# Limiting how many row gathers the GpSimd queue keeps in flight in the DLRM tower kernel

A Trainium2 kernel in raw Bass, reviewed for correctness before it was run.

## The reference

~~~python
import numpy as np
import jax
import jax.numpy as jnp
def _softmax(x, axis=-1):
    return jax.nn.softmax(x, axis=axis)
def _gelu(x):
    return jax.nn.gelu(x, approximate=True)
def _silu(x):
    return jax.nn.silu(x)
def _sigmoid(x):
    return jax.nn.sigmoid(x)
def _layernorm(x, axis=-1, eps=1e-05):
    m = jnp.mean(x, axis=axis, keepdims=True)
    v = jnp.var(x, axis=axis, keepdims=True)
    return (x - m) / jnp.sqrt(v + eps)
def _scatter_add(tgt, idx, src, axis=0):
    return tgt.at[idx].add(src)
def _segment_sum(src, seg, n):
    return jax.ops.segment_sum(src, seg, n)
kernel_name = 'mk_dlrm_tower_d1_rec_r8_547c8e'
def setup_inputs(seed: int=0):
    np.random.seed(seed)
    _w = jnp.asarray
    def _rec_inputs():
        import jax
        import jax.numpy as jnp
        _tk = jax.random.key(seed)
        ids = jnp.stack([jax.random.randint(jax.random.fold_in(_tk, 200 + f), (512,), 0, v, jnp.int32) for f, v in enumerate([125000, 1000, 1000, 12500, 1000, 12500, 12500, 12500, 1250, 12500, 12500, 12500, 1250, 1250, 12500, 1250, 1000, 1000, 1000, 1250, 1000, 1000, 1250, 1250, 1000, 1000])], axis=1)
        tbl_0 = 0.05 * jax.random.normal(jax.random.fold_in(_tk, 500 + 0), (125000, 128), jnp.float32)
        tbl_1 = 0.05 * jax.random.normal(jax.random.fold_in(_tk, 500 + 1), (1000, 128), jnp.float32)
        tbl_2 = 0.05 * jax.random.normal(jax.random.fold_in(_tk, 500 + 2), (1000, 128), jnp.float32)
        tbl_3 = 0.05 * jax.random.normal(jax.random.fold_in(_tk, 500 + 3), (12500, 128), jnp.float32)
        tbl_4 = 0.05 * jax.random.normal(jax.random.fold_in(_tk, 500 + 4), (1000, 128), jnp.float32)
        tbl_5 = 0.05 * jax.random.normal(jax.random.fold_in(_tk, 500 + 5), (12500, 128), jnp.float32)
        tbl_6 = 0.05 * jax.random.normal(jax.random.fold_in(_tk, 500 + 6), (12500, 128), jnp.float32)
        tbl_7 = 0.05 * jax.random.normal(jax.random.fold_in(_tk, 500 + 7), (12500, 128), jnp.float32)
        tbl_8 = 0.05 * jax.random.normal(jax.random.fold_in(_tk, 500 + 8), (1250, 128), jnp.float32)
        tbl_9 = 0.05 * jax.random.normal(jax.random.fold_in(_tk, 500 + 9), (12500, 128), jnp.float32)
        tbl_10 = 0.05 * jax.random.normal(jax.random.fold_in(_tk, 500 + 10), (12500, 128), jnp.float32)
        tbl_11 = 0.05 * jax.random.normal(jax.random.fold_in(_tk, 500 + 11), (12500, 128), jnp.float32)
        tbl_12 = 0.05 * jax.random.normal(jax.random.fold_in(_tk, 500 + 12), (1250, 128), jnp.float32)
        tbl_13 = 0.05 * jax.random.normal(jax.random.fold_in(_tk, 500 + 13), (1250, 128), jnp.float32)
        tbl_14 = 0.05 * jax.random.normal(jax.random.fold_in(_tk, 500 + 14), (12500, 128), jnp.float32)
        tbl_15 = 0.05 * jax.random.normal(jax.random.fold_in(_tk, 500 + 15), (1250, 128), jnp.float32)
        tbl_16 = 0.05 * jax.random.normal(jax.random.fold_in(_tk, 500 + 16), (1000, 128), jnp.float32)
        tbl_17 = 0.05 * jax.random.normal(jax.random.fold_in(_tk, 500 + 17), (1000, 128), jnp.float32)
        tbl_18 = 0.05 * jax.random.normal(jax.random.fold_in(_tk, 500 + 18), (1000, 128), jnp.float32)
        tbl_19 = 0.05 * jax.random.normal(jax.random.fold_in(_tk, 500 + 19), (1250, 128), jnp.float32)
        tbl_20 = 0.05 * jax.random.normal(jax.random.fold_in(_tk, 500 + 20), (1000, 128), jnp.float32)
        tbl_21 = 0.05 * jax.random.normal(jax.random.fold_in(_tk, 500 + 21), (1000, 128), jnp.float32)
        tbl_22 = 0.05 * jax.random.normal(jax.random.fold_in(_tk, 500 + 22), (1250, 128), jnp.float32)
        tbl_23 = 0.05 * jax.random.normal(jax.random.fold_in(_tk, 500 + 23), (1250, 128), jnp.float32)
        tbl_24 = 0.05 * jax.random.normal(jax.random.fold_in(_tk, 500 + 24), (1000, 128), jnp.float32)
        tbl_25 = 0.05 * jax.random.normal(jax.random.fold_in(_tk, 500 + 25), (1000, 128), jnp.float32)
        _rk = jax.random.fold_in(_tk, 7)
        r_bottom_output = -0.000520686 + 1.00062 * jax.random.normal(jax.random.fold_in(_rk, 101), (512, 128), jnp.float32)
        W_top1 = 0.0456912 * jax.random.normal(jax.random.fold_in(_tk, 801), (479, 512), jnp.float32)
        W_top2 = 0.0441942 * jax.random.normal(jax.random.fold_in(_tk, 802), (512, 256), jnp.float32)
        W_top3 = 0.0625 * jax.random.normal(jax.random.fold_in(_tk, 803), (256, 1), jnp.float32)
        b_top1 = jnp.zeros((512,), jnp.float32)
        b_top2 = jnp.zeros((256,), jnp.float32)
        return (r_bottom_output, ids, tbl_0, tbl_1, tbl_2, tbl_3, tbl_4, tbl_5, tbl_6, tbl_7, tbl_8, tbl_9, tbl_10, tbl_11, tbl_12, tbl_13, tbl_14, tbl_15, tbl_16, tbl_17, tbl_18, tbl_19, tbl_20, tbl_21, tbl_22, tbl_23, tbl_24, tbl_25, W_top1, b_top1, W_top2, b_top2, W_top3)
    r_bottom_output, ids, tbl_0, tbl_1, tbl_2, tbl_3, tbl_4, tbl_5, tbl_6, tbl_7, tbl_8, tbl_9, tbl_10, tbl_11, tbl_12, tbl_13, tbl_14, tbl_15, tbl_16, tbl_17, tbl_18, tbl_19, tbl_20, tbl_21, tbl_22, tbl_23, tbl_24, tbl_25, W_top1, b_top1, W_top2, b_top2, W_top3 = _rec_inputs()
    def _L0_rec_setup():
        import jax, jax.numpy as jnp
        import numpy as np
        NUM_FEATURES = 27
        _TRIU_I, _TRIU_J = np.triu_indices(NUM_FEATURES, k=1)
        key = jax.random.key(seed)
        k1, k2 = jax.random.split(key)
        bottom_output = jax.random.normal(k1, (2048, 128), dtype=jnp.float32)
        embeddings = jax.random.normal(k2, (2048, 26, 128), dtype=jnp.float32)
        return {'bottom_output': bottom_output, 'embeddings': embeddings}
    _L0_rec_all = _L0_rec_setup()
    _L0_rec_in = {k: v for k, v in _L0_rec_all.items() if k in ()}
    del _L0_rec_all
    return {'r_bottom_output': r_bottom_output, 'ids': ids, 'tbl_0': tbl_0, 'tbl_1': tbl_1, 'tbl_2': tbl_2, 'tbl_3': tbl_3, 'tbl_4': tbl_4, 'tbl_5': tbl_5, 'tbl_6': tbl_6, 'tbl_7': tbl_7, 'tbl_8': tbl_8, 'tbl_9': tbl_9, 'tbl_10': tbl_10, 'tbl_11': tbl_11, 'tbl_12': tbl_12, 'tbl_13': tbl_13, 'tbl_14': tbl_14, 'tbl_15': tbl_15, 'tbl_16': tbl_16, 'tbl_17': tbl_17, 'tbl_18': tbl_18, 'tbl_19': tbl_19, 'tbl_20': tbl_20, 'tbl_21': tbl_21, 'tbl_22': tbl_22, 'tbl_23': tbl_23, 'tbl_24': tbl_24, 'tbl_25': tbl_25, 'W_top1': W_top1, 'b_top1': b_top1, 'W_top2': W_top2, 'b_top2': b_top2, 'W_top3': W_top3}
def reference(r_bottom_output, ids, tbl_0, tbl_1, tbl_2, tbl_3, tbl_4, tbl_5, tbl_6, tbl_7, tbl_8, tbl_9, tbl_10, tbl_11, tbl_12, tbl_13, tbl_14, tbl_15, tbl_16, tbl_17, tbl_18, tbl_19, tbl_20, tbl_21, tbl_22, tbl_23, tbl_24, tbl_25, W_top1, b_top1, W_top2, b_top2, W_top3):
    import jax
    import jax.numpy as jnp
    def _L0_rec_ref(bottom_output, embeddings):
        import jax, jax.numpy as jnp
        import numpy as np
        NUM_FEATURES = 27
        _TRIU_I, _TRIU_J = np.triu_indices(NUM_FEATURES, k=1)
        all_emb = jnp.concatenate([bottom_output[:, None, :], embeddings], axis=1)
        gram = jnp.einsum('bfd,bgd->bfg', all_emb, all_emb)
        return gram[:, _TRIU_I, _TRIU_J]
    e = jnp.stack([tbl_0[ids[:, 0]], tbl_1[ids[:, 1]], tbl_2[ids[:, 2]], tbl_3[ids[:, 3]], tbl_4[ids[:, 4]], tbl_5[ids[:, 5]], tbl_6[ids[:, 6]], tbl_7[ids[:, 7]], tbl_8[ids[:, 8]], tbl_9[ids[:, 9]], tbl_10[ids[:, 10]], tbl_11[ids[:, 11]], tbl_12[ids[:, 12]], tbl_13[ids[:, 13]], tbl_14[ids[:, 14]], tbl_15[ids[:, 15]], tbl_16[ids[:, 16]], tbl_17[ids[:, 17]], tbl_18[ids[:, 18]], tbl_19[ids[:, 19]], tbl_20[ids[:, 20]], tbl_21[ids[:, 21]], tbl_22[ids[:, 22]], tbl_23[ids[:, 23]], tbl_24[ids[:, 24]], tbl_25[ids[:, 25]]], axis=1)
    z = _L0_rec_ref(r_bottom_output, e)
    z = z.reshape(z.shape[0], -1)
    h = jnp.concatenate([z, r_bottom_output], axis=1)
    h = jnp.maximum(h @ W_top1 + b_top1, 0.0)
    h = jnp.maximum(h @ W_top2 + b_top2, 0.0)
    y = h @ W_top3
    return y
_drawn_inputs = setup_inputs
def setup_inputs(seed=0):
    import zlib
    import numpy as np
    out = dict(_drawn_inputs(seed))
    spreads = {'b_top1': (0.0, 0.1), 'b_top2': (0.0, 0.1)}
    factors = {}
    for name, (base, spread) in spreads.items():
        noise = np.random.default_rng([zlib.crc32(name.encode()), seed]).standard_normal(out[name].shape)
        drawn = base * np.exp(spread * noise) if base else spread * noise
        out[name] = jnp.asarray(drawn.astype(out[name].dtype))
    for name, factor in factors.items():
        out[name] = (out[name] * factor).astype(out[name].dtype)
    return out
~~~

## The kernel before

This version passed the check below.

~~~python
from contextlib import ExitStack
import concourse.bass as bass
from concourse import mybir
F32 = mybir.dt.float32
F32R = mybir.dt.float32r
I32 = mybir.dt.int32
ALU = mybir.AluOpType
ACT = mybir.ActivationFunctionType
B = 512
D = 128
TABLES = 26
NF = TABLES + 1
LANES = 128
TILES = B // LANES
Q = 4
QP = 32
U = LANES // Q
LOOKED_UP = [1, 2, 4, 16, 17, 18, 20, 21, 24, 25]
NL = len(LOOKED_UP)
GATHERED = [i for i in range(TABLES) if i not in LOOKED_UP]
NG = len(GATHERED)
SLOTS = [0] + [i + 1 for i in GATHERED + LOOKED_UP]
GROUP = 4
GROUPS = [range(a, min(a + GROUP, NG + 1)) for a in range(1, NG + 1, GROUP)]
TURNS = len(GROUPS)
ROWS = 1000
KP = 125
KC = ROWS // KP
HALF = KC // 2
SPREAD = 112
DELTAS = NF // 2
ZG = 9
ZC = NF // ZG
ZK = ZG * DELTAS
H1, H2 = 512, 256
M1, M2 = H1 // 128, H2 // 128
UNIT = 16
UNITS = U // UNIT
BANKS = 4
WARM_UP = 14
OH_RING = 4
HL_RING = 2
RAW_RING = 3
ROW_RING = 3
BY_DVE = HALF - 1
def slot_of(j):
    return 1 + NG + j
def work_order():
    order = []
    behind = {1: (0, 0), 2: (0, 1), 3: (0, 2), 4: (0, 3), 5: (1, 0), 6: (1, 1), 7: (1, 2), 8: (1, 3), 9: (2, 0)}
    order += [("compare", 0, 0)]
    for j in range(NL):
        if j + 1 < NL:
            order.append(("compare", j + 1, 0))
        order.append(("look", j, 0))
        if j in behind:
            order.append(("turn", *behind[j]))
    order += [("gram", 0, 0), ("gram", 0, 1), ("turn", 2, 1), ("gram", 1, 0), ("pairs", 0, 0),
              ("gram", 1, 1), ("l1", 0, 0), ("l1", 0, 1), ("turn", 2, 2), ("l2", 0, 0), ("l2", 0, 1),
              ("pairs", 1, 0), ("turn", 2, 3), ("l3", 0, 0), ("l1", 1, 0), ("gram", 2, 0), ("gram", 2, 1),
              ("l1", 1, 1), ("turn", 3, 0), ("pairs", 2, 0), ("l2", 1, 0), ("l2", 1, 1), ("turn", 3, 1),
              ("l1", 2, 0), ("l1", 2, 1), ("l3", 1, 0), ("turn", 3, 2), ("l2", 2, 0), ("l2", 2, 1),
              ("turn", 3, 3), ("gram", 3, 0), ("gram", 3, 1), ("l3", 2, 0), ("pairs", 3, 0),
              ("l1", 3, 0), ("l1", 3, 1), ("l2", 3, 0), ("l2", 3, 1), ("l3", 3, 0)]
    return order
ORDER = work_order()
USES = [use for use in ORDER if use[0] not in ("compare", "gram")]
def bank(step, i, part=0):
    return USES.index((step, i, part)) % BANKS
def turn_count(t, g):
    return TURNS * t + g + 1
def tower(nc, bottom, ids, ids_t, tables, w1, b1, w2, b2, w3, out):
    ctx = ExitStack()
    with ctx:
        def sb(name, shape, dt=F32):
            return ctx.enter_context(nc.sbuf_tensor(name, shape, dt))
        def sem(name):
            return ctx.enter_context(nc.semaphore(name))
        ids_sb = sb("ids_sb", [128, TILES * TABLES], I32)
        bot = sb("bot", [128, B])
        rows = sb("rows", [128, ROW_RING, NG, D])
        emb = sb("emb", [128, TILES, LANES, QP])
        gram = sb("gram", [128, 2, NF, U])
        pairs = sb("pairs", [128, NF - 1 + DELTAS, QP])
        z = sb("z", [128, NF * DELTAS])
        zt = sb("zt", [ZK, 2, ZC, LANES])
        h1 = sb("h1", [128, 2, M1, LANES])
        h2 = sb("h2", [128, 2, M2, LANES])
        y = sb("y", [1, B])
        raw = sb("raw", [KP, RAW_RING, KC * D])
        hi = sb("hi", [KP, HL_RING, KC * D], F32R)
        lo = sb("lo", [KP, HL_RING, KC * D], F32R)
        idt_i = sb("idt_i", [NL, B], I32)
        idt = sb("idt", [NL, B], F32R)
        pick_row = sb("pick_row", [NL, NL, 128], F32R)
        far = sb("far", [KP, 2, B])
        onehot = sb("onehot", [KP, OH_RING, HALF, B], F32R)
        row_i = sb("row_i", [KP, KC], I32)
        row_f = sb("row_f", [KP, KC])
        neg_row = sb("neg_row", [KP, KC])
        ident = sb("ident", [128, 128])
        w1z = sb("w1z", [ZK, ZC, H1])
        w1b = sb("w1b", [128, H1])
        w2_sb = sb("w2_sb", [128, M1, H2])
        w3_sb = sb("w3_sb", [128, M2])
        b1_sb = sb("b1_sb", [128, M1])
        b2_sb = sb("b2_sb", [128, M2])
        ring = ctx.enter_context(nc.psum_tensor("ring", [128, BANKS, 512], F32))
        gps = ctx.enter_context(nc.psum_tensor("gps", [128, 2 * UNITS, 512], F32))
        ids_in = sem("ids_in")
        bot_in = sem("bot_in")
        w_in = sem("w_in")
        first_raw_in = sem("first_raw_in")
        raw_in = [sem(f"raw_in{k}") for k in range(RAW_RING)]
        idt_in = sem("idt_in")
        rows_in = [[sem(f"rows_in{t}_{g}") for g in range(TURNS)] for t in range(TILES)]
        out_done = sem("out_done")
        ident_set = sem("ident_set")
        ones_set = sem("ones_set")
        pad_set = sem("pad_set")
        row_set = sem("row_set")
        row_ready = sem("row_ready")
        hi_ready = sem("hi_ready")
        lo_ready = sem("lo_ready")
        idt_ready = sem("idt_ready")
        pick_ready = sem("pick_ready")
        ids_spread = sem("ids_spread")
        far_ready = sem("far_ready")
        oh_dve = sem("oh_dve")
        oh_act = sem("oh_act")
        oh_used = sem("oh_used")
        turned = sem("turned")
        emb_look = sem("emb_look")
        emb_bot = sem("emb_bot")
        emb_turned = sem("emb_turned")
        gram_done = sem("gram_done")
        cut_act = sem("cut_act")
        cut_dve = sem("cut_dve")
        pairs_ready = sem("pairs_ready")
        z_ready = sem("z_ready")
        pairs_done = sem("pairs_done")
        zt_ready = sem("zt_ready")
        l1_done = sem("l1_done")
        h1_act = sem("h1_act")
        h1_dve = sem("h1_dve")
        l2_done = sem("l2_done")
        h2_act = sem("h2_act")
        h2_dve = sem("h2_dve")
        l3_done = sem("l3_done")
        y_ready = sem("y_ready")
        block = ctx.enter_context(nc.Block())
        @block.sync
        def _(sp):
            def load_rows(j, c0, c1, landed):
                table = tables[LOOKED_UP[j]].rearrange("(p k) d -> p (k d)", k=KC)
                for p0, p1 in ((0, SPREAD), (SPREAD, KP)):
                    sp.dma_start(raw[p0:p1, j % RAW_RING, c0 * D:c1 * D],
                                 table[p0:p1, c0 * D:c1 * D]).then_inc(landed, 16)
            sp.dma_start(idt_i[:], ids_t).then_inc(idt_in, 16)
            load_rows(0, 0, HALF, first_raw_in)
            load_rows(0, HALF, KC, raw_in[0])
            for j in range(1, NL):
                if j >= RAW_RING:
                    sp.wait_ge(lo_ready, 2 * (j - RAW_RING + 1))
                load_rows(j, 0, KC, raw_in[j % RAW_RING])
                if j == NL // 2:
                    sp.dma_start(bot[:], bottom).then_inc(bot_in, 16)
            sp.dma_start(w1z[:], w1[0:ZC * ZK, :].rearrange("(c k) n -> k c n", c=ZC)).then_inc(w_in, 16)
            sp.dma_start(w1b[:], w1[ZC * ZK:, :]).then_inc(w_in, 16)
            sp.dma_start(w2_sb[:], w2.rearrange("(c k) n -> k c n", c=M1)).then_inc(w_in, 16)
            sp.dma_start(w3_sb[:], w3).then_inc(w_in, 16)
            sp.dma_start(b1_sb[:], b1).then_inc(w_in, 16)
            sp.dma_start(b2_sb[:], b2).then_inc(w_in, 16)
            for t in range(TILES):
                sp.wait_ge(y_ready, t + 1)
                sp.dma_start(out[t * LANES:(t + 1) * LANES, :].rearrange("b o -> o b"),
                             y[:, t * LANES:(t + 1) * LANES]).then_inc(out_done, 16)
            sp.wait_ge(out_done, 16 * TILES)
        @block.gpsimd
        def _(pool):
            nc.gpsimd.iota(row_i[:], pattern=[[1, KC]], base=0, channel_multiplier=KC).then_inc(row_set, 1)
            pool.wait_ge(ones_set, 1)
            nc.gpsimd.affine_select(out=ident[:], in_=ident[:], compare_op=ALU.is_equal, fill=0.0, base=0,
                                    pattern=[[-1, 128]], channel_multiplier=1).then_inc(ident_set, 1)
            pool.wait_ge(ids_in, 16)
            for t in range(TILES):
                for g, slots in enumerate(GROUPS):
                    if t >= ROW_RING:
                        pool.wait_ge(turned, turn_count(t - ROW_RING, g))
                    for slot in slots:
                        table = GATHERED[slot - 1]
                        col = t * TABLES + table
                        nc.gpsimd.indirect_dma_start(
                            out=rows[:, t % ROW_RING, slot - 1, :], out_offset=None, in_=tables[table],
                            in_offset=bass.IndirectOffsetOnAxis(ap=ids_sb[:, col:col + 1], axis=0),
                        ).then_inc(rows_in[t][g], 16)
        @block.scalar
        def _(act):
            def split(j):
                if j >= HL_RING:
                    act.wait_ge(oh_used, 2 * (j - HL_RING + 1))
                if j == 0:
                    act.wait_ge(first_raw_in, 32)
                    nc.scalar.copy(hi[:, 0, 0:HALF * D], raw[:, 0, 0:HALF * D]).then_inc(hi_ready, 1)
                    act.wait_ge(raw_in[0], 32)
                    nc.scalar.copy(hi[:, 0, HALF * D:], raw[:, 0, HALF * D:]).then_inc(hi_ready, 1)
                    return
                act.wait_ge(raw_in[j % RAW_RING], 32 * (j // RAW_RING + 1))
                nc.scalar.copy(hi[:, j % HL_RING, :], raw[:, j % RAW_RING, :]).then_inc(hi_ready, 2)
            act.dma_start(ids_sb[:], ids).then_inc(ids_in, 16)
            for step, t, part in ORDER:
                if step == "compare":
                    act.wait_ge(ids_spread, 2 * t + 2)
                    if t == 0:
                        act.wait_ge(row_ready, 2)
                    for half in range(2):
                        c = half * HALF + BY_DVE
                        if t:
                            act.wait_ge(oh_act, 2 * (t - 1) + half + 1)
                        nc.scalar.activation(far[:, half, :], gps[0:KP, 2 + t % 2, :], ACT.Abs,
                                             bias=neg_row[:, c:c + 1]).then_inc(far_ready, 1)
                    for half in range(2):
                        n = 2 * t + half
                        act.wait_ge(far_ready, n + 1)
                        if n >= OH_RING:
                            act.wait_ge(oh_used, n - OH_RING + 1)
                        nc.scalar.activation(onehot[:, n % OH_RING, BY_DVE, :], far[:, half, :], ACT.Relu,
                                             bias=1.0, scale=-1.0).then_inc(oh_act, 1)
                    if t < HL_RING:
                        split(t)
                elif step == "look":
                    act.wait_ge(oh_used, 2 * (t + 1))
                    nc.scalar.copy(emb[:, :, :, slot_of(t)],
                                   ring[:, bank(step, t), :].rearrange("d (t p) -> d t p", t=TILES)
                                   ).then_inc(emb_look, 1)
                    if t + HL_RING < NL:
                        split(t + HL_RING)
                    if t == NL - 2:
                        act.wait_ge(bot_in, 16)
                        nc.scalar.copy(emb[:, :, :, 0].rearrange("d t (u q) -> d t q u", q=Q),
                                       bot[:].rearrange("d (t q u) -> d t q u", t=TILES, q=Q)).then_inc(emb_bot, 1)
                elif step == "turn":
                    act.wait_ge(turned, turn_count(t, part))
                    b = bank(step, t, part)
                    slots = GROUPS[part]
                    n = len(slots)
                    nc.scalar.copy(emb[:, t, :, slots[0]:slots[0] + n],
                                   ring[:, b, 0:n * LANES].rearrange("d (p f) -> d p f", f=n)
                                   ).then_inc(emb_turned, 1)
                elif step == "gram":
                    if part == 1:
                        continue
                    if t >= 2:
                        act.wait_ge(pairs_ready, 2 * (t - 1))
                    act.wait_ge(gram_done, t * UNITS + 1)
                    nc.scalar.copy(gram[:, t % 2, :, 0:UNIT].rearrange("p g u -> p u g"),
                                   gps[:, t % 2 * UNITS, 0:UNIT * NF].rearrange("p (u g) -> p u g", g=NF)
                                   ).then_inc(cut_act, 1)
                elif step == "pairs":
                    if t >= 2:
                        act.wait_ge(l1_done, 2 * (t - 1))
                    act.wait_ge(pairs_done, t + 1)
                    b = bank(step, t)
                    nc.scalar.copy(zt[:, t % 2, :, :], ring[0:ZK, b, 0:ZC * LANES].rearrange("k (c p) -> k c p", c=ZC)
                                   ).then_inc(zt_ready, 1)
                elif step == "l1":
                    if t == 0:
                        act.wait_ge(w_in, 16 * 6)
                    if t >= 2:
                        act.wait_ge(l2_done, M2 * (t - 1))
                    if part == 0:
                        continue
                    b = bank(step, t, 1)
                    act.wait_ge(l1_done, 2 * t + 2)
                    for n in range(M1 // 2):
                        m = M1 // 2 + n
                        nc.scalar.activation(h1[:, t % 2, m, :], ring[:, b, n * LANES:(n + 1) * LANES], ACT.Relu,
                                             bias=b1_sb[:, m:m + 1]).then_inc(h1_act, 1)
                elif step == "l2":
                    if t >= 2:
                        act.wait_ge(l3_done, t - 1)
                    if part == 1:
                        continue
                    b = bank(step, t, 0)
                    act.wait_ge(l2_done, M2 * t + 1)
                    nc.scalar.activation(h2[:, t % 2, 0, :], ring[:, b, 0:LANES], ACT.Relu,
                                         bias=b2_sb[:, 0:1]).then_inc(h2_act, 1)
                elif step == "l3":
                    b = bank(step, t)
                    act.wait_ge(l3_done, t + 1)
                    nc.scalar.copy(y[0:1, t * LANES:(t + 1) * LANES], ring[0:1, b, 0:LANES]).then_inc(y_ready, 1)
        @block.vector
        def _(dve):
            nc.vector.memset(ident[:], 1.0).then_inc(ones_set, 1)
            dve.wait_ge(row_set, 1)
            nc.vector.tensor_copy(row_f[:], row_i[:]).then_inc(row_ready, 1)
            nc.vector.tensor_scalar(neg_row[:], row_i[:], -1.0, None, ALU.mult).then_inc(row_ready, 1)
            dve.wait_ge(ident_set, 1)
            nc.vector.tensor_copy(pick_row[:], ident[0:NL, 0:NL].unsqueeze(2).broadcast_to([NL, NL, 128])
                                  ).then_inc(pick_ready, 1)
            nc.vector.memset(emb[:, :, :, NF:QP], 0.0).then_inc(pad_set, 1)
            dve.wait_ge(idt_in, 16)
            nc.vector.tensor_copy(idt[:], idt_i[:]).then_inc(idt_ready, 1)
            dve.wait_ge(row_ready, 2)
            for step, t, part in ORDER:
                if step == "compare":
                    dve.wait_ge(ids_spread, 2 * t + 1)
                    for half in range(2):
                        n = 2 * t + half
                        if n >= OH_RING:
                            dve.wait_ge(oh_used, n - OH_RING + 1)
                        for k in range(BY_DVE):
                            c = half * HALF + k
                            ins = nc.vector.tensor_scalar(onehot[:, n % OH_RING, k, :], gps[0:KP, t % 2, :],
                                                          row_f[:, c:c + 1], None, ALU.is_equal)
                        ins.then_inc(oh_dve, 1)
                        if half == 0 or t == 0:
                            start, end = (half * HALF * D, (half + 1) * HALF * D) if t == 0 else (0, KC * D)
                            dve.wait_ge(hi_ready, 2 * t + (half + 1 if t == 0 else 2))
                            if t >= HL_RING:
                                dve.wait_ge(oh_used, 2 * (t - HL_RING + 1))
                            nc.vector.tensor_tensor(lo[:, t % HL_RING, start:end], raw[:, t % RAW_RING, start:end],
                                                    hi[:, t % HL_RING, start:end].bitcast(F32),
                                                    ALU.subtract).then_inc(lo_ready, 1 if t == 0 else 2)
                elif step == "gram":
                    if t >= 2:
                        dve.wait_ge(pairs_ready, 2 * (t - 1))
                    if part == 0:
                        continue
                    dve.wait_ge(gram_done, t * UNITS + 2)
                    nc.vector.tensor_copy(gram[:, t % 2, :, UNIT:2 * UNIT].rearrange("p g u -> p u g"),
                                          gps[:, t % 2 * UNITS + 1, 0:UNIT * NF].rearrange("p (u g) -> p u g", g=NF)
                                          ).then_inc(cut_dve, 1)
                    dve.wait_ge(cut_dve, t + 1)
                    dve.wait_ge(cut_act, t + 1)
                    if t:
                        dve.wait_ge(z_ready, t)
                    nc.vector.transpose(pairs[:, 0:NF - 1, :], gram[:, t % 2, 1:NF, :]).then_inc(pairs_ready, 1)
                    nc.vector.transpose(pairs[:, NF - 1:, :], gram[:, t % 2, 0:DELTAS, :]).then_inc(pairs_ready, 1)
                    dve.wait_ge(pairs_ready, 2 * (t + 1))
                    if t:
                        dve.wait_ge(pairs_done, t)
                    start = pairs[:, 0, 0:1]
                    picked = bass.AP(start.tensor, start.offset, [list(start.ap[0]), [QP + 1, NF], [QP, DELTAS]])
                    nc.vector.tensor_copy(z[:].rearrange("p (g e) -> p g e", g=NF), picked).then_inc(z_ready, 1)
                elif step == "l1":
                    if t == 0:
                        dve.wait_ge(w_in, 16 * 6)
                    if t >= 2:
                        dve.wait_ge(l2_done, M2 * (t - 1))
                    if part == 1:
                        continue
                    b = bank(step, t, 0)
                    dve.wait_ge(l1_done, 2 * t + 1)
                    for m in range(M1 // 2):
                        nc.vector.tensor_scalar(h1[:, t % 2, m, :], ring[:, b, m * LANES:(m + 1) * LANES],
                                                b1_sb[:, m:m + 1], 0.0, ALU.add, ALU.max).then_inc(h1_dve, 1)
                elif step == "l2":
                    if t >= 2:
                        dve.wait_ge(l3_done, t - 1)
                    if part == 0:
                        continue
                    b = bank(step, t, 1)
                    dve.wait_ge(l2_done, M2 * t + 2)
                    nc.vector.tensor_scalar(h2[:, t % 2, 1, :], ring[:, b, 0:LANES],
                                            b2_sb[:, 1:2], 0.0, ALU.add, ALU.max).then_inc(h2_dve, 1)
        @block.tensor
        def _(pe):
            def wait_emptied(step, t, part=0):
                n = USES.index((step, t, part))
                if n < BANKS:
                    return
                was, i, g = USES[n - BANKS]
                if was == "look":
                    pe.wait_ge(emb_look, i + 1)
                elif was == "turn":
                    pe.wait_ge(emb_turned, turn_count(i, g))
                elif was == "pairs":
                    pe.wait_ge(zt_ready, i + 1)
                elif was == "l1":
                    pe.wait_ge(h1_act if g else h1_dve, M1 // 2 * (i + 1))
                elif was == "l2":
                    pe.wait_ge(h2_dve if g else h2_act, i + 1)
                elif was == "l3":
                    pe.wait_ge(y_ready, i + 1)
            pe.wait_ge(ident_set, 1)
            for n in range(WARM_UP):
                nc.tensor.matmul(gps[:, 0, 0:LANES], ident[:], ident[:], start=True, stop=True)
            for step, t, part in ORDER:
                b = bank(step, t, part) if step not in ("gram", "compare") else None
                if step == "compare":
                    if t == 0:
                        pe.wait_ge(pick_ready, 1)
                        pe.wait_ge(idt_ready, 1)
                    if t >= 2:
                        pe.wait_ge(oh_dve, 2 * (t - 1))
                        pe.wait_ge(far_ready, 2 * (t - 1))
                    for bank_of in (0, 2):
                        nc.tensor.matmul(gps[:, bank_of + t % 2, :], pick_row[:, t, :], idt[:], start=True, stop=True
                                         ).then_inc(ids_spread, 1)
                elif step == "look":
                    wait_emptied(step, t)
                    for half in range(2):
                        n = 2 * t + half
                        pe.wait_ge(oh_dve, n + 1)
                        pe.wait_ge(hi_ready, n + 1)
                        for part_of in (hi, lo):
                            if part_of is lo:
                                pe.wait_ge(lo_ready, n + 1)
                            for k in range(HALF):
                                c = HALF * half + k
                                if part_of is hi and k == BY_DVE:
                                    pe.wait_ge(oh_act, n + 1)
                                mm = nc.tensor.matmul(ring[:, b, :], part_of[:, t % HL_RING, c * D:(c + 1) * D],
                                                      onehot[:, n % OH_RING, k, :],
                                                      start=(c == 0 and part_of is hi),
                                                      stop=(c == KC - 1 and part_of is lo))
                        mm.then_inc(oh_used, 1)
                elif step == "turn":
                    wait_emptied(step, t, part)
                    slots = GROUPS[part]
                    pe.wait_ge(rows_in[t][part], 16 * len(slots))
                    turn = ring[:, b, 0:len(slots) * LANES].rearrange("d (p f) -> d p f", f=len(slots))
                    for n, slot in enumerate(slots):
                        mm = nc.tensor.transpose(turn[:, :, n], rows[:, t % ROW_RING, slot - 1, :],
                                                 ident[:])
                    mm.then_inc(turned, 1)
                elif step == "gram":
                    if t == 0:
                        pe.wait_ge(emb_bot, 1)
                        pe.wait_ge(emb_look, NL)
                        pe.wait_ge(pad_set, 1)
                    pe.wait_ge(emb_turned, turn_count(t, TURNS - 1))
                    if t >= 2:
                        pe.wait_ge(cut_dve if part else cut_act, t - 1)
                    for k in range(UNIT):
                        for q in range(Q):
                            one = emb[:, t, Q * (UNIT * part + k) + q, :]
                            mm = nc.tensor.matmul(gps[QP * q:QP * q + QP, t % 2 * UNITS + part, k * NF:(k + 1) * NF],
                                                  one, one[:, 0:NF], start=True, stop=True)
                    mm.then_inc(gram_done, 1)
                elif step == "pairs":
                    wait_emptied(step, t)
                    pe.wait_ge(z_ready, t + 1)
                    for c in range(ZC):
                        mm = nc.tensor.transpose(ring[0:ZK, b, c * LANES:(c + 1) * LANES],
                                                 z[:, c * ZK:(c + 1) * ZK], ident[:])
                    mm.then_inc(pairs_done, 1)
                elif step == "l1":
                    if t == 0:
                        pe.wait_ge(w_in, 16 * 6)
                    wait_emptied(step, t, part)
                    for n in range(M1 // 2):
                        m = part * M1 // 2 + n
                        o = ring[:, b, n * LANES:(n + 1) * LANES]
                        nc.tensor.matmul(o, w1b[:, m * 128:(m + 1) * 128], bot[:, t * LANES:(t + 1) * LANES],
                                         start=True, stop=False)
                        if n == 0:
                            pe.wait_ge(zt_ready, t + 1)
                        for c in range(ZC):
                            mm = nc.tensor.matmul(o, w1z[:, c, m * 128:(m + 1) * 128], zt[:, t % 2, c, :],
                                                  start=False, stop=(c == ZC - 1))
                    mm.then_inc(l1_done, 1)
                elif step == "l2":
                    wait_emptied(step, t, part)
                    for k in range(M1):
                        half, n = divmod(k, M1 // 2)
                        if part == 0:
                            pe.wait_ge(h1_act if half else h1_dve, M1 // 2 * t + n + 1)
                        mm = nc.tensor.matmul(ring[:, b, 0:LANES], w2_sb[:, k, part * 128:(part + 1) * 128],
                                              h1[:, t % 2, k, :], start=(k == 0), stop=(k == M1 - 1))
                    mm.then_inc(l2_done, 1)
                elif step == "l3":
                    wait_emptied(step, t)
                    for k in range(M2):
                        pe.wait_ge(h2_dve if k % 2 else h2_act, t + 1)
                        mm = nc.tensor.matmul(ring[0:1, b, 0:LANES], w3_sb[:, k:k + 1], h2[:, t % 2, k, :],
                                              start=(k == 0), stop=(k == M2 - 1))
                    mm.then_inc(l3_done, 1)
def pair_rows():
    rows = []
    for g in range(NF):
        for delta in range(1, DELTAS + 1):
            i, j = sorted((SLOTS[g], SLOTS[(g + delta) % NF]))
            rows.append(i * (2 * NF - i - 1) // 2 + j - i - 1)
    return rows
def kernel(**inputs):
    import numpy as np
    import concourse.bacc as bacc
    from concourse.bass_utils import run_bass_kernel_spmd
    nc = bacc.Bacc("TRN2", target_bir_lowering=False, num_devices=1)
    arrays = {}
    def given(name, array):
        array = np.ascontiguousarray(array)
        arrays[name] = array
        return nc.dram_tensor(name, array.shape, mybir.dt.from_np(array.dtype), kind="ExternalInput").ap()
    w1 = np.asarray(inputs["W_top1"])
    order = pair_rows() + list(range(NF * DELTAS, w1.shape[0]))
    ids = np.asarray(inputs["ids"]).reshape(TILES, Q, U, TABLES).transpose(0, 2, 1, 3).reshape(TILES, LANES, TABLES)
    bottom_d = given("bottom_t", np.asarray(inputs["r_bottom_output"]).T)
    ids_d = given("ids", ids.transpose(1, 0, 2).reshape(LANES, TILES * TABLES))
    ids_t_d = given("ids_t", ids.reshape(B, TABLES).T[LOOKED_UP])
    tables_d = [given(f"tbl_{i}", inputs[f"tbl_{i}"]) for i in range(TABLES)]
    w1_d = given("w1", w1[order])
    b1_d = given("b1", np.asarray(inputs["b_top1"]).reshape(M1, 128).T)
    w2_d = given("w2", inputs["W_top2"])
    b2_d = given("b2", np.asarray(inputs["b_top2"]).reshape(M2, 128).T)
    w3_d = given("w3", np.asarray(inputs["W_top3"]).reshape(M2, 128).T)
    out_d = nc.dram_tensor("out", (B, 1), F32, kind="ExternalOutput").ap()
    tower(nc, bottom_d, ids_d, ids_t_d, tables_d, w1_d, b1_d, w2_d, b2_d, w3_d, out_d)
    return run_bass_kernel_spmd(nc, [arrays], core_ids=[0]).results[0]["out"]
~~~

## The change

The GpSimd engine issues 64 indirect gathers, sixteen per batch tile, and until now it ran ahead as far as the row ring allowed. The change sets a window, `IN_FLIGHT = 2`: before it issues a gather, the engine waits for the gather two places earlier to complete. It reuses the per-group semaphores `rows_in[t][g]`, turning the running gather index into a tile, a group and a count. The aim is to stop the gathers crowding the shared DMA engines while the Sync queue streams the looked-up tables.

~~~diff
--- before.py
+++ after.py
@@ -37,8 +37,9 @@
 UNIT = 16
 UNITS = U // UNIT
 BANKS = 4
 WARM_UP = 14
+IN_FLIGHT = 2
 OH_RING = 4
 HL_RING = 2
 RAW_RING = 3
 ROW_RING = 3
@@ -187,8 +188,12 @@
                 for g, slots in enumerate(GROUPS):
                     if t >= ROW_RING:
                         pool.wait_ge(turned, turn_count(t - ROW_RING, g))
                     for slot in slots:
+                        before = NG * t + slot - 1 - IN_FLIGHT
+                        if before >= 0:
+                            was, row = divmod(before, NG)
+                            pool.wait_ge(rows_in[was][row // GROUP], 16 * (row % GROUP + 1))
                         table = GATHERED[slot - 1]
                         col = t * TABLES + table
                         nc.gpsimd.indirect_dma_start(
                             out=rows[:, t % ROW_RING, slot - 1, :], out_offset=None, in_=tables[table],
~~~

## The check

The check is the build for the chip, then a run in the instruction-level simulator with its race detector on. The run must end, and the outputs must be finite and agree with the reference within bounds. The ways it can end:

A. it passes
B. a data race: two accesses to the same memory (SBUF, PSUM or DRAM) that nothing orders, a PSUM bank conflict among them
C. a semaphore race: a wait that different increments can meet, or an increment or clear that is not ordered with a wait and can change what the wait sees
D. deadlock or hang: instructions wait on each other for ever, whether the build finds the cycle, the simulator stops, or the run times out
E. NaN or inf turns up in an output or on the way
F. wrong values: finite, but they differ from the reference by more than the check allows
G. a read of memory that was never written or still holds another tile's data, or an access out of bounds
H. the build refuses the kernel: no space, an operand or instruction that the hardware rules do not allow, or a check of the builder such as low-precision accumulation
I. the chip stops the program with an error

## The review, before the run

Only the GpSimd stream changes. It gains one wait per gather, so the risks are index arithmetic, deadlock, ring reuse, and what the new wait really proves.

**Index arithmetic.** `NG` is 16 and `GROUPS` is slots 1-4, 5-8, 9-12 and 13-16. `slot - 1` therefore runs 0..15, and `row // GROUP` names the group whose semaphore that gather increments. `before = NG * t + slot - 1 - IN_FLIGHT` is the running index less two. For t=1, slot 1 it is 14, giving `was`=0, `row`=14, group 3 and a threshold of 48. This is correct, and negative values are skipped.

**Deadlock.** Each new wait names gathers already issued by the same queue, and those complete without any engine's help. The largest threshold is 64 and each group receives 4 × 16 = 64. The older wait `pool.wait_ge(turned, turn_count(t - ROW_RING, g))` at t=3 needs tile 0's turns. Those need only gathers issued long before, plus look-up work that does not depend on GpSimd gathers. No cycle exists.

**Ring reuse and data.** `rows[:, t % ROW_RING, slot - 1, :]` is written by the gather and read by the PE transposes after `pe.wait_ge(rows_in[t][part], 16 * len(slots))`. That wait still asks for 64, the full count of a semaphore used by one group of one tile. Reuse at t=3 is still held by `turned`. Values, shapes, dtypes and PSUM banks are untouched. Slower gathers change only timing.

**What the new wait proves.** This is the place that deserves the least trust. All four gathers of a group end in `.then_inc(rows_in[t][g], 16)` on one semaphore. With a window of two, the gather after the one being waited for has already been issued.

- Before row 2, the wait is `rows_in[0][0] >= 16`. Rows 0 and 1 are both in flight on that semaphore. Row 1's 16, or a mixture of the two, can meet it.
- Before row 3, the wait is `>= 32`. Rows 1 and 2 are the intended pending pair. The value can come from rows 0 and 2 while row 1 is unfinished.
- Before row 4, the wait is `>= 48`, with rows 2 and 3 outstanding. The same ambiguity applies.
- Before row 5, the wait is `>= 64`. All four increments are needed, so this one is sound.

Three of the four waits on each group are ambiguous.

Being on one queue does not help. The Trainium skill's page "DMA: Bandwidth & Descriptors" says that a DMA's 16 is a count over SDMA engines that finish independently. It adds that a threshold for one DMA can be reached early with increments from a later DMA on the same semaphore, and asks for one semaphore per in-flight slot.

The version before never did this. `rows_in` was read only at a group's full count, and `w_in` only at 96. The two halves of the first table load use `first_raw_in` and `raw_in[0]`, so neither wait sees the other's increments. Later `raw_in` rounds are separated by `lo_ready`.

No data depends on the new waits, so an early pass would not corrupt values. A detector that checks whether a wait has one determined set of increments does not need a data consequence. It should object at the first such wait, `rows_in0_0 >= 16` before the third gather. The remaining doubt is whether it treats gathers on one software queue as completing in order, in which case the version passes.

**Other letters.** No new memory access appears, so B and G would need a hole in the old ordering. The build sees only extra semaphore waits.

Chances: A 0.21, B 0.02, C 0.72, D 0.02, E 0.00, F 0.01, G 0.01, H 0.01, I 0.00.

Forecast: C.

## The result

The version failed with a semaphore race.

~~~text
SemaphoreRace: Pool (I-112) waits for semaphore $108 rows_in0_0 >= 16, which can be met by Pool (I-106) (incremented it to 16) and also by Pool (I-109) (incremented it to 32): on hardware the wait may pass after either.
~~~

## The repair

A later version passed the same check. Against the failing version:

~~~diff
--- before.py
+++ after.py
@@ -114,7 +114,7 @@
         first_raw_in = sem("first_raw_in")
         raw_in = [sem(f"raw_in{k}") for k in range(RAW_RING)]
         idt_in = sem("idt_in")
-        rows_in = [[sem(f"rows_in{t}_{g}") for g in range(TURNS)] for t in range(TILES)]
+        rows_in = [[sem(f"rows_in{t}_{n}") for n in range(NG)] for t in range(TILES)]
         out_done = sem("out_done")
         ident_set = sem("ident_set")
         ones_set = sem("ones_set")
@@ -191,14 +191,13 @@
                     for slot in slots:
                         before = NG * t + slot - 1 - IN_FLIGHT
                         if before >= 0:
-                            was, row = divmod(before, NG)
-                            pool.wait_ge(rows_in[was][row // GROUP], 16 * (row % GROUP + 1))
+                            pool.wait_ge(rows_in[before // NG][before % NG], 16)
                         table = GATHERED[slot - 1]
                         col = t * TABLES + table
                         nc.gpsimd.indirect_dma_start(
                             out=rows[:, t % ROW_RING, slot - 1, :], out_offset=None, in_=tables[table],
                             in_offset=bass.IndirectOffsetOnAxis(ap=ids_sb[:, col:col + 1], axis=0),
-                        ).then_inc(rows_in[t][g], 16)
+                        ).then_inc(rows_in[t][slot - 1], 16)
         @block.scalar
         def _(act):
             def split(j):
@@ -424,7 +423,8 @@
                 elif step == "turn":
                     wait_emptied(step, t, part)
                     slots = GROUPS[part]
-                    pe.wait_ge(rows_in[t][part], 16 * len(slots))
+                    for slot in slots:
+                        pe.wait_ge(rows_in[t][slot - 1], 16)
                     turn = ring[:, b, 0:len(slots) * LANES].rearrange("d (p f) -> d p f", f=len(slots))
                     for n, slot in enumerate(slots):
                         mm = nc.tensor.transpose(turn[:, :, n], rows[:, t % ROW_RING, slot - 1, :],
~~~

## Which parts matter

Each of these was run through the same check:

- only the part of the repair at lines 194 to 195 (from `was, row = divmod(before, NG)`) of the failing version: was refused by the build ("IndexError: list index out of range /   line 514, in kernel: tower(nc, bottom_d, ids_d, ids_t_d, tables_d, w1_d, b1_d, w2_d, b2_d, w3_d, out_d) /   line 180, in tower: @block.gpsimd")
- only the part of the repair at lines 201 to 201 (from `).then_inc(rows_in[t][g], 16)`) of the failing version: was refused by the build ("IndexError: list index out of range /   line 515, in kernel: tower(nc, bottom_d, ids_d, ids_t_d, tables_d, w1_d, b1_d, w2_d, b2_d, w3_d, out_d) /   line 180, in tower: @block.gpsimd")
- only the part of the repair at lines 427 to 427 (from `pe.wait_ge(rows_in[t][part], 16 * len(slots))`) of the failing version: was refused by the build ("IndexError: list index out of range /   line 516, in kernel: tower(nc, bottom_d, ids_d, ids_t_d, tables_d, w1_d, b1_d, w2_d, b2_d, w3_d, out_d) /   line 372, in tower: @block.tensor")
- the repair without its part at lines 117 to 117 (from `rows_in = [[sem(f"rows_in{t}_{g}") for g in range(TURNS)] for t in ran`) of the failing version: was refused by the build ("IndexError: list index out of range /   line 515, in kernel: tower(nc, bottom_d, ids_d, ids_t_d, tables_d, w1_d, b1_d, w2_d, b2_d, w3_d, out_d) /   line 180, in tower: @block.gpsimd")
- the repair without its part at lines 194 to 195 (from `was, row = divmod(before, NG)`) of the failing version: deadlocked ("DeadlockException: Deadlock detected! / simulate(): machine quiescent with 14 timeline(s) still parked — deadlock: /   core 0 I-116: parked on SemWait { wait: SyncWait { sync_type: semaphore, id: 108, ant_name: Some("rows_in0_0"), wait_mode: sem_ge_imm, wait_value: Some(32), wait_reg: None }, receive_overhead_ns: 8 }")
- the repair without its part at lines 427 to 427 (from `pe.wait_ge(rows_in[t][part], 16 * len(slots))`) of the failing version: deadlocked ("DeadlockException: Deadlock detected! / simulate(): machine quiescent with 14 timeline(s) still parked — deadlock: /   core 0 I-295: parked on SemWait { wait: SyncWait { sync_type: semaphore, id: 187, ant_name: Some("turned"), wait_mode: sem_ge_imm, wait_value: Some(1), wait_reg: None }, receive_overhead_ns: 8 }")

## Why

The fault is in the two lines of the new wait, taken together with the increment below them:

`was, row = divmod(before, NG)`
`pool.wait_ge(rows_in[was][row // GROUP], 16 * (row % GROUP + 1))`
`).then_inc(rows_in[t][g], 16)`

The wait is meant to say that gather number `before` has landed. All four gathers of a group add 16 to one semaphore, so the value says how much has landed in total, not which gather it came from.

**The reported wait.** A threshold of 16 on `rows_in0_0` needs `was` = 0, group 0 and `row % GROUP` = 0, so `before` = 0. That is the wait in front of the third gather of tile 0 (slot 3: 0 + 3 - 1 - 2 = 0). Two gathers precede it in GpSimd code order, slots 1 and 2, and both increment `rows_in[0][0]`. They are the message's I-106 (to 16) and I-109 (to 32). Nothing between them waits for slot 1, so either can supply the first 16. The Trainium skill's page "DMA: Bandwidth & Descriptors" gives the mechanism: a DMA's 16 is a count over engines that finish independently, and two DMAs in flight on one semaphore can fill each other's count.

By the same arithmetic the thresholds 32 and 48 are ambiguous. With 48, for example, rows 2 and 3 are both out. Only 64 needs all four increments. The tool reported the first wait only, so its verdict on the others is not shown.

**What the repair does.** It gives each gather its own semaphore. Four edits do this and they depend on one another:

- Line 117 makes `NG` semaphores per tile instead of `TURNS`. Without it the build stops with an IndexError, since an index up to 15 meets a list of four.
- Line 201 increments `rows_in[t][slot - 1]`. Taken alone it fails with the same IndexError. The repair without it was not run.
- Lines 194-195 wait for 16 on the semaphore of gather `before`. Left out, the old expression asks `rows_in0_0 >= 32` in front of the fourth gather (`before` = 1). In code order only slot 1's gather, earlier on the same queue, increments that semaphore, so it stops at 16 and GpSimd parks for good. This is an unreachable count, not a cycle.
- Line 427 makes PE wait for 16 on each slot's semaphore. Left out, PE's first turn asks for 64 on `rows_in[0][0]`, which again stops at 16. PE never performs the transposes whose last one increments `turned`. The parked `turned >= 1` fits both ScalarE's wait for that turn and GpSimd's ring wait at t = 3, group 0; the message does not name the engine.

With all four, one wait at 16 can be met by one gather only. That removes the ambiguity and makes the window hold; it does not merely quiet the check. The cut itself is lines 117, 194-195 and 201. Line 427 does not touch the reported race but has to follow the new layout. No line of the repair is unrelated.

The version before the change, without any window, also passed. Whether the window saves time is not shown.

## On a chip

By the code, no wrong output would follow: PE still waits for all 64 of a group before it reads the rows, and reuse of the ring is still held by `turned`. The DMA page of the skill and the tool's words ("on hardware the wait may pass after either") support that the wait could pass while the gather it names is unfinished, so the limit of two in flight would not hold exactly. No chip run is shown.

## The review in hindsight

The review was right, down to the instruction: it named `rows_in0_0 >= 16` before the third gather as the first wait the detector would refuse. The deciding step was to list, for each threshold, which gathers were still outstanding on that semaphore, instead of stopping once the index arithmetic came out correct. It also separated the question of data safety from the question of whether the wait has one determined cause, and so did not take harmless values as a pass.

The doubt it left open, whether gathers on one software queue count as completing in order, is settled by the message for this wait on the semaphore they share: they do not.

One small slip: "Three of the four waits on each group are ambiguous" does not hold for the last group of tile 3. There `before` ends at 61, so of the new waits that group has only those at 16 and 32, both ambiguous. The verdict does not depend on it.

## What to carry to other kernels

When a change adds a wait below a semaphore's full count, list every DMA that may be in flight on that semaphore at that point. If more than one is, with nothing that makes the later one wait for the earlier, and the threshold needs some of their increments but not all, the count does not identify which has landed, even when all come from one queue. A sliding window of n outstanding DMAs, which waits for them one at a time, needs a separate semaphore for each one in flight. When a shared semaphore is split, change the allocation, the increments and every waiter together: the partial repairs here ended in an IndexError or a deadlock on a count no longer reachable.
